# A change to a kernel

A Trainium2 kernel in raw Bass. Each change is traced through the code before it is run; then its result is given, and at the end why.

## The inputs

From the reference program:

~~~python
kernel_name = 'mk_gnn_ffn_d2_gnn_r8_84eec6'
~~~

The reference program's inputs, by name, type and shape:

~~~text
x: float32 [6250, 256]
src: int32 [100000]
dst: int32 [100000]
edge_attr_64: float32 [100000, 64]
L0_gnn_W1: float32 [256, 256]
L0_gnn_b1: float32 [256]
L0_gnn_g1: float32 [256]
L0_gnn_be1: float32 [256]
L0_gnn_W2: float32 [256, 256]
L0_gnn_b2: float32 [256]
L0_gnn_g2: float32 [256]
L0_gnn_be2: float32 [256]
L0_gnn_W3: float32 [256, 256]
L0_gnn_b3: float32 [256]
L0_gnn_g3: float32 [256]
L0_gnn_be3: float32 [256]
L0_ffn_Wr: float32 [256, 8]
L0_ffn_br: float32 [8]
L0_ffn_ln_g: float32 [8, 256]
L0_ffn_ln_b: float32 [8, 256]
L0_ffn_W1: float32 [8, 256, 1024]
L0_ffn_b1: float32 [8, 1024]
L0_ffn_W2: float32 [8, 1024, 256]
L0_ffn_b2: float32 [8, 256]
L1_gnn_W_fc: float32 [256, 256]
L1_gnn_W_e: float32 [64, 256]
L1_gnn_attn_h: float32 [8, 32]
L1_gnn_attn_e: float32 [8, 32]
L1_gnn_attn_t: float32 [8, 32]
L1_gnn_bias: float32 [8, 32]
L1_ffn_attention_mask: float32 [8, 1, 1, 512]
L1_ffn_wr: float32 [256, 1]
L1_ffn_br: float32 [1]
L1_ffn_w1: float32 [256, 1024]
L1_ffn_b1: float32 [1024]
L1_ffn_w2: float32 [1024, 256]
L1_ffn_b2: float32 [256]
~~~

## The kernel

This version passes the check below. Parts that the changes do not touch are left out, as marked.

~~~python
import math
from contextlib import ExitStack
import concourse.bass as bass
from concourse import mybir
import numpy as np
F32 = mybir.dt.float32
BF16 = mybir.dt.bfloat16
I32 = mybir.dt.int32
ALU = mybir.AluOpType
ACT = mybir.ActivationFunctionType
AX = mybir.AxisListType
P = 128
N = 6250
E = 100000
F = 256
# ... lines 16 to 21 left out
G = 8
ITERS = -(-(ET + NT - 1) // (2 * G))
NPAIR = ITERS * 2 * G
AG = 2 * G
GROUPS = NPAIR // AG
# ... lines 27 to 31 left out
HEADS = 8
# ... lines 33 to 36 left out
HC = HID // P
# ... lines 38 to 43 left out
    def next(self):
        self.base += 1
        return self.base
# ... lines 47 to 79 left out
def wait_earlier(eng, sem, d, k, each):
    if not isinstance(d, int):
# ... lines 82 to 87 left out
def _build(nc, t, out, top):
    uses = {}
    def sb(name, shape, dt=F32, ctx=top):
        uses[name] = uses.get(name, 0) + 1
        return ctx.enter_context(nc.sbuf_tensor(f"{name}_{uses[name]}", shape, dt))
# ... lines 93 to 105 left out
    def dram(name, shape, dt=F32):
        return nc.dram_tensor(name, shape, dt, kind="Internal").ap()
    ps = [top.enter_context(nc.psum_tensor(f"ps{i}", [P, 512], F32)) for i in range(8)]
# ... lines 109 to 122 left out
    DUMMY = (EXPERTS - 1) * REGION + MT
# ... lines 124 to 136 left out
    HROW = HD + 1
    HCOLS = HEADS * HROW
# ... lines 139 to 141 left out
    ee_table = dram("ee_table", [P, NPAIR * HEADS])
# ... lines 143 to 146 left out
    onehot_ready, aggregated, added = sem("onehot_ready"), sem("aggregated"), sem("added")
# ... lines 148 to 177 left out
    def in_registers(eng, row, most):
        return nc.values_load_multi_w_load_instructions(row, [eng.engine], min_val=0, max_val=most,
# ... lines 180 to 202 left out
        for _ in range(3):
# ... lines 204 to 239 left out
    def edge_tables():
        with ExitStack() as ctx, PhaseSems() as sem:
# ... lines 242 to 249 left out
            mm = sb("mm", [P, 2, ETB], F32, ctx)
# ... lines 251 to 276 left out
            rows = (E - full) // P
            rest = E - full - rows * P
            block = nc.Block()
            with block as block:
# ... lines 281 to 296 left out
                def _(sp):
                    sp.wait_ge(padded.h, 2)
                    for k, a in enumerate((t["src"], t["dst"])):
                        sp.dma_start(edges_i[:, 0:lastb, k, :], a[0:full].rearrange("(b p l) -> p b l", p=P, l=P)).then_inc(edges_in.h, 16)
                        sp.dma_start(edges_i[0:rows, lastb, k, :], a[full:full + rows * P].rearrange("(p l) -> p l", l=P)).then_inc(edges_in.h, 16)
                        sp.dma_start(edges_i[rows:rows + 1, lastb, k, P - rest:P], a[E - rest:E].rearrange("(p l) -> p l", p=1)).then_inc(edges_in.h, 16)
# ... lines 303 to 437 left out
    def degrees():
        LO = 8
        HI = P // LO
        GROUPS8 = NPAIR // G
# ... lines 442 to 445 left out
        with ExitStack() as ctx, PhaseSems() as sem:
            crossed = sb("crossed", [P, GROUPS8 * LO * G], BF16, ctx)
            digits = crossed[:].bitcast(F32)
            dst_i = digits[:, 0:NPAIR].bitcast(I32)
            hi_i = digits[:, NPAIR:2 * NPAIR].bitcast(I32)
            hi_f = digits[:, 2 * NPAIR:3 * NPAIR]
# ... lines 452 to 455 left out
            hi_b = sb("hi_b", [P, NPAIR], BF16, ctx)
            lo_b = sb("lo_b", [P, NPAIR], BF16, ctx)
# ... lines 458 to 473 left out
            with nc.Block() as block:
# ... lines 475 to 481 left out
                def _(g):
# ... lines 483 to 491 left out
                    g.tensor_scalar(change[:, :, 1:AG + 1], differs[:, 0:NPAIR].rearrange("p (n j) -> p n j", j=AG), 1.0, -BIG, ALU.min, ALU.mult).then_inc(change_set.h, 1)
                    g.wait_ge(change_set.h, 2)
                @block.vector
                def _(v):
                    v.tensor_copy(dst_i, pdl[:, 0:NPAIR])
# ... lines 497 to 502 left out
                    v.scalar_tensor_tensor(lo_b[:], hi_f, -float(LO), pdl[:, 0:NPAIR], ALU.mult, ALU.add)
                    v.drain()
                    def mark(h):
                        lo, hi = (FILL * f for f in HALVES[h])
                        for part, hot, many in ((hi_b, hot_hi, HI), (lo_b, hot_lo, LO)):
                            for j in range(many):
                                op = v.tensor_scalar(hot[:, lo:hi, j * G:(j + 1) * G], part[:, lo * G:hi * G].rearrange("p (g n) -> p g n", n=G), float(j), None, ALU.is_equal)
# ... lines 510 to 554 left out
                def _(pe):
# ... lines 556 to 570 left out
                    for n in range(G):
                        mm = pe.matmul(ps[7][0:GROUPS8, n:n + 1], drow_f[:, 0:NPAIR].rearrange("p (g n) -> p n g", n=G)[:, n, :], ones[0:1, 0:1], start=True, stop=True)
# ... lines 573 to 596 left out
    class NodeNorm:
# ... lines 598 to 628 left out
        def rows(self, v, src, dst, d, ready):
# ... lines 630 to 671 left out
    class EdgeTerms:
        def __init__(self, sem):
# ... lines 674 to 678 left out
            self.terms = part(NPAIR * HEADS).rearrange("p (n e) -> p n e", e=HEADS)
            self.rows = part(2 * G * EDIM).rearrange("p (h j c) -> p h j c", h=2, j=G)
# ... lines 681 to 692 left out
        def load(self, sp, i, h):
            first_edges = in_registers(sp, prow[1:2, bass.ds((2 * i + h) * G, G)], E - P)
            sp.wait_ge(self.turned.h, 2 * i + h + 1)
            for b in range(G):
                sp.dma_start(self.rows[:, h, b, :], t["edge_attr_64"][bass.ds(first_edges[b], P), :]).then_inc(self.landed[h].h, 16)
        def store(self, sp):
            sp.wait_ge(self.stored.h, 2 * ITERS + 2)
            sp.dma_start(ee_table, self.terms.rearrange("p n e -> p (n e)")).then_inc(self.done.h, 16)
        def vector(self, v):
            for s in (self.turned, self.kept, self.multiplied, self.stored):
                v.sem_inc(s.h, 2)
            v.wait_ge(self.weights_in.h, 16 * 3)
            v.memset(self.weights, 0.0).then_inc(v_step.h, 1)
            v.tensor_tensor(self.we, self.we, self.attn, ALU.mult).then_inc(v_step.h, 1)
            v_step.next()
            v.wait_ge(v_step.h, v_step.next())
            for j in range(2):
                r = slice(j * EDIM, (j + 1) * EDIM)
                v.tensor_reduce(self.weights[r, j * HEADS:(j + 1) * HEADS], self.we[r, :].rearrange("p (h d) -> p h d", d=HD), AX.X, ALU.add).then_inc(self.weights_set.h, 1)
        def out(self, h):
            return ps[3][:, h * G * HEADS:(h + 1) * G * HEADS]
        def keep(self, a, i, h):
            a.wait_ge(self.turned.h, 2 * i + h + 1 + 2)
            a.wait_ge(self.multiplied.h, 2 * i + h + 1)
            a.activation(self.turned_rows[:, h].rearrange("p j n -> p (j n)"), ps[2][:], ACT.Copy).then_inc(self.kept.h, 1)
            a.wait_ge(self.multiplied.h, 2 * i + h + 1 + 2)
            a.activation(self.terms[:, bass.ds((2 * i + h) * G, G), :], self.out(h).rearrange("p (j e) -> p j e", e=HEADS), ACT.Copy).then_inc(self.stored.h, 1)
        def turn(self, pe, q, i, h):
            pe.wait_ge(self.landed[h].h, 16 * G * (i + 1))
            pe.wait_ge(self.kept.h, q + 2)
            for j in range(G // 2):
                mm = pe.transpose(ps[2][:, j * P:(j + 1) * P], self.rows[:, h, 2 * j:2 * j + 2, :].rearrange("p a c -> p (a c)"), ident[:])
            mm.then_inc(self.turned.h, 1)
        def multiply(self, pe, q, h):
            pe.wait_ge(self.kept.h, q + 1 + 2)
            pe.wait_ge(self.stored.h, q + 2)
            for j in range(G // 2):
                mm = pe.matmul(self.out(h)[:, j * 2 * HEADS:(j + 1) * 2 * HEADS], self.turned_rows[:, h, j, :], self.weights, start=True, stop=True)
            mm.then_inc(self.multiplied.h, 1)
    def first_table():
        STEP = 4
        CHUNKS = [(lo, min(lo + STEP, NT)) for lo in range(0, NT, STEP)]
        with ExitStack() as ctx, PhaseSems() as sem:
            scale = sb("scale0", [P, NT], F32, ctx)
            offset = sb("offset0", [P, NT], F32, ctx)
            scale_ready, rows_set, rows_scaled, rows_kept = sem("scale_ready"), sem("rows_set0"), sem("rows_scaled0"), sem("rows_kept0")
            with nc.Block() as block:
                @block.sync
                def _(sp):
                    both = 0
                    for n, (lo, hi) in enumerate(CHUNKS):
                        if hi - lo > 1:
                            both += 1
                        sp.wait_ge(rows_set.h, both)
                        sp.wait_ge(rows_scaled.h, n + 1)
                        sp.dma_start(tables[0][lo * P:hi * P, :].rearrange("(d p) f -> p d f", p=P), acc[:, lo:hi, :]).then_inc(rows_kept.h, 16)
                    sp.wait_ge(rows_kept.h, 16 * len(CHUNKS))
                @block.vector
                def _(v):
                    v.tensor_tensor(scale[:], x_rstd[:], dinv[:], ALU.mult)
                    v.drain()
                    v.scalar_tensor_tensor(offset[:], x_mean[:], -1.0, scale[:], ALU.mult, ALU.mult).then_inc(scale_ready.h, 1)
                    v.drain()
                    for lo, hi in CHUNKS:
                        for d in range(lo + (hi - lo) // 2, hi):
                            op = v.tensor_scalar(acc[:, d, 0:F], feat[:, d, :], scale[:, d:d + 1], offset[:, d:d + 1], ALU.mult, ALU.add)
                        op.then_inc(rows_scaled.h, 1)
                @block.scalar
                def _(a):
                    a.wait_ge(scale_ready.h, 1)
                    for lo, hi in CHUNKS:
                        if hi - lo > 1:
                            for d in range(lo, lo + (hi - lo) // 2):
                                op = a.activation(acc[:, d, 0:F], feat[:, d, :], ACT.Identity, bias=offset[:, d:d + 1], scale=scale[:, d:d + 1])
                            op.then_inc(rows_set.h, 1)
            x_loaded.base += 32
    first_table()
    opening.close()
    def gcn():
        HALVES = 2 * ITERS
# ... lines 773 to 780 stand in the diff
            done = sb("done_tile", [P, F + 4], F32, ctx)
            turned_y = sb("turned_y", [P, FC, P], F32, ctx)
            turned_u = sb("turned_u", [3, P], F32, ctx)
            spare = shared[:, NT * (F + 1):NT * (F + 1) + 7 * FC * F].rearrange("p (m c f) -> p m c f", c=FC, f=F)
            w, w1_t, scaled_t, mix_t, mix = spare[:, 0:3], spare[:, 3], spare[:, 4], spare[:, 5], spare[:, 6]
            coef = sb("coef", [3, F], F32, ctx)
            b_rows = sb("b_rows", [1, 3, F], F32, ctx)
            pick_b = sb("pick_b", [1, 3], F32, ctx)
            bn = sb("bn", [P, FC, NT, 6], F32, ctx)
            mv = sb("bn_mv", [P, FC, 2], F32, ctx)
            var = sb("bn_var", [P, FC], F32, ctx)
            rstd = sb("bn_rstd", [P, FC], F32, ctx)
            tmp = sb("bn_tmp", [P, FC], F32, ctx)
            v_col = sb("v_col", [P, FC], F32, ctx)
            lhs3 = sb("lhs3", [P, FC, 3], F32, ctx)
            blank = sb("blank", [P, CLEAR, FX], F32, ctx)
            place_in = sb("blank_place", [P, 2, CLEAR], F32, ctx)
            zeros_out = sem("zeros_out")
            mark_step = sem("gcn_mark_step")
            edges = EdgeTerms(sem)
            w_in, pick_set, w1_turned, w1_kept = sem("gcn_w_in"), sem("pick_set"), sem("w1_turned"), sem("w1_kept")
            y_ready, t_ready = sem("y_ready"), sem("t_ready")
            table_kept, y_turned, y_kept, h_ready, h_seen, x_in = (sem(n) for n in ("table_kept", "y_turned", "turned_y_kept", "h_ready", "h_seen", "x_in"))
            affine_set, mixed, mix_kept = (sem(n) for n in ("affine_set", "mixed", "mix_kept"))
# ... lines 805 to 814 stand in the diff
                    if i < LAG:
                        first(i)
            def placed_tile(eng, j):
                return in_registers(eng, order_i[0:1, bass.ds(j, 1)], NT - 1)[0]
            with nc.Block() as block:
                @block.gpsimd
                def _(g):
                    for k in range(3):
                        if k > 0:
                            g.wait_ge(table_kept.h, 16 * NT * k)
                        for n in range(NPAIR):
                            if k > 0 or n >= RING:
                                g.wait_ge(aggregated.h, (k * NPAIR + n - RING) // 2 + 1)
                            g.indirect_dma_start(rows[:, n % RING, :], None, tables[k % 2],
                                                 bass.IndirectOffsetOnAxis(ap=psrc[:, n:n + 1], axis=0)).then_inc(row_sem[n % RING].h, 16)
                @block.sync
                def _(sp):
                    for k in range(3):
                        sp.dma_start(w[:, k], t[f"L0_gnn_W{k + 1}"].rearrange("(c p) n -> p c n", p=P)).then_inc(w_in.h, 16)
                        sp.dma_start(b_rows[:, k, :], t[f"L0_gnn_b{k + 1}"].rearrange("(a f) -> a f", a=1)).then_inc(w_in.h, 16)
                    with nc.allow_non_contiguous_dma("vectors of 256 features onto partitions"):
                        for k in range(3):
                            for j, name in enumerate(("g", "be", "b")):
                                sp.dma_start(vecs[:, k, j, :], t[f"L0_gnn_{name}{k + 1}"].rearrange("(c p) -> p c", p=P)).then_inc(w_in.h, 16)
                    edges.load_weights(sp)
                    def keep_rows(k, j):
                        d = placed_tile(sp, j)
                        sp.wait_ge(t_ready.h, k * NT + j + 1)
                        sp.dma_start(tables[(k + 1) % 2][bass.ds(d * P, P), :], rows_of(acc, d)).then_inc(table_kept.h, 16)
                    def load_x(j):
                        d = placed_tile(sp, j)
                        sp.wait_ge(y_ready.h, 2 * NT + j + 1)
                        sp.dma_start(acc[:, bass.ds(d, 1), 0:F].rearrange("p a f -> p (a f)"), x_padded[bass.ds(d * P, P), :]).then_inc(x_in.h, 16)
                    for i in range(LAG + 1):
                        for h in range(2):
                            edges.load(sp, i, h)
                    for i in range(LAG + 1, ITERS):
                        for h in range(2):
                            edges.load(sp, i, h)
                        keep_rows(0, i - LAG - 1)
                    for j in range(ITERS - LAG - 1, NT):
                        keep_rows(0, j)
                    edges.store(sp)
                    sp.wait_ge(pick_set.h, 1)
                    def clear(m):
                        sp.dma_start(slot_rows[m * CLEAR * P:(m + 1) * CLEAR * P, :].rearrange("(p r) f -> p (r f)", p=P),
                                     blank[:].rearrange("p r f -> p (r f)")).then_inc(zeros_out.h, 16)
                    def keep_hot(i, half):
                        for h in range(2):
                            sp.wait_ge(onehot_ready.h, HALVES + 2 * i + h + 1)
                            sp.dma_start(hot_table[bass.ds(i, 1), :, h * G * P:(h + 1) * G * P].rearrange("a p f -> (a p) f"),
                                         hot[:, 2 * half + h].rearrange("p b n -> p (b n)")).then_inc(hot_kept[2 * half + h].h, 16)
                    def keep_and_clear(j):
                        keep_rows(1, j)
                        clear(j)
                    for i in range(LAG + 2):
                        keep_hot(i, i % 2)
                    keep_and_clear(0)
                    for i in range(LAG + 2, ITERS):
                        keep_hot(i, i % 2)
                        keep_and_clear(i - LAG - 1)
                    for j in range(ITERS - LAG - 1, NT):
                        keep_and_clear(j)
                    sp.dma_start(resid[NPAD:NPAD + P, :], blank[:, 0, 0:F]).then_inc(zeros_out.h, 16)
                    sp.wait_ge(x_kept.h, 16)
                    for j in range(NT):
                        load_x(j)
                        clear(NT + j)
                        if 2 * NT + j < CLEARS:
                            clear(2 * NT + j)
                    sp.wait_ge(edges.done.h, 16)
                    sp.wait_ge(zeros_out.h, 16 * (CLEARS + 1))
                    for u in range(4):
                        sp.wait_ge(hot_kept[u].h, 4 * HALVES)
                    sp.wait_ge(table_kept.h, 16 * 2 * NT)
                    sp.wait_ge(x_in.h, 16 * NT)
                @block.vector
                def _(v):
                    def add_pairs(k, i, h, tiles, pairs):
                        q = 2 * i + h
                        for b in pairs:
                            row = rows_of(acc, tiles[b])
# ... lines 897 to 903 stand in the diff
                        v.drain()
                        v.tensor_copy(done[:, F + 1:F + 4], u[:, 0:3])
                        v.tensor_scalar(done[:, 0:F + 1], rows_of(acc, d), dinv[:, bass.ds(d, 1)], None, ALU.mult).then_inc(y_ready.h, 1)
                        v.drain()
                        if k < 2:
                            v.tensor_copy(u[:, k:k + 1], done[:, F:F + 1])
                            v.tensor_scalar(rows_of(acc, d), done[:, 0:F + 1], dinv[:, bass.ds(d, 1)], None, ALU.mult).then_inc(t_ready.h, 1)
                    def stats(k, j):
                        at = bn[:, :, bass.ds(j, 1), :].rearrange("p c a s -> p c (a s)")
                        if k == 2:
                            d = placed_tile(v, j)
                            v.wait_ge(hidden_kept.h, j + 1)
                            for c in range(FC):
                                v.bn_stats(at[:, c], rows_of(feat, d)[:, c * P:(c + 1) * P])
                            return
                        v.wait_ge(h_ready.h, k * NT + j + 1)
                        for c in range(FC):
                            op = v.bn_stats(at[:, c], ps[1][:, c * P:(c + 1) * P])
                        op.then_inc(h_seen.h, 1)
                    def iteration(k, i, half, j):
                        tiles = node_tiles_of(v, 2 * i)
                        if j is not None:
                            take(k, j)
                        add_pairs(k, i, 0, tiles, range(0, G))
                        tiles = node_tiles_of(v, 2 * i + 1)
                        add_pairs(k, i, 1, tiles, range(0, G))
                        if j is not None:
                            stats(k, j)
                    def close_stats(k):
                        if k < 2:
                            v.wait_ge(h_seen.h, (k + 1) * NT + 1)
                        v.drain()
                        for c in range(FC):
                            v.bn_aggr(mv[:, c, :], bn[:, c].rearrange("p j s -> p (j s)"))
                        v.drain()
                        v.tensor_tensor(tmp[:], mv[:, :, 0], mv[:, :, 0], ALU.mult)
                        v.drain()
                        v.scalar_tensor_tensor(var[:], tmp[:], -float(NPAD - N) / N, mv[:, :, 1], ALU.mult, ALU.add)
                        v.drain()
                        v.tensor_scalar(var[:], var[:], float(NPAD) / N, EPS, ALU.mult, ALU.add)
                        v.drain()
                        roots[k].vector(v)
                        v.tensor_tensor(gain[:], rstd[:], vecs[:, k, 0, :], ALU.mult)
                        v.drain()
                        if k == 0:
                            v.scalar_tensor_tensor(tmp[:], mv[:, :, 0], float(NPAD) / N, vecs[:, k, 2, :], ALU.mult, ALU.add)
                            v.drain()
                            v.tensor_tensor(tmp[:], tmp[:], gain[:], ALU.mult)
                        else:
                            v.scalar_tensor_tensor(tmp[:], mv[:, :, 0], float(NPAD) / N, gain[:], ALU.mult, ALU.mult)
                        v.drain()
                        v.tensor_tensor(shift[:], vecs[:, k, 1, :], tmp[:], ALU.subtract)
                        v.drain()
                    def mix_next(k):
                        if k == 1:
                            v.wait_ge(mix_kept.h, 1)
                        for c in range(FC):
                            v.tensor_scalar(scaled_t[:, c, :], (w1_t if k == 0 else mix_t)[:, c, :], gain[:, c:c + 1], None, ALU.mult)
                        v.tensor_tensor(tmp[:], gain[:], vecs[:, k, 2, :], ALU.mult)
                        v.drain()
                        v.tensor_tensor(shift[:], shift[:], tmp[:], ALU.add)
                        v.drain()
                        v.tensor_copy(lhs3[:, :, 0], shift[:])
                        if k == 1:
                            v.tensor_tensor(lhs3[:, :, 1], v_col[:], gain[:], ALU.mult)
                        v.drain()
                        v.nop().then_inc(affine_set.h, 1)
                    v.sem_inc(h_seen.h, 1)
                    v.memset(pick_b[:, 0:2], 0.0)
                    v.memset(pick_b[:, 2:3], 1.0)
                    v.memset(blank[:], 0.0)
                    v.drain()
                    for r in range(CLEAR):
                        v.tensor_scalar(place_in[:, 0, r:r + 1], u_cols[:, 0, 3:4], float(CLEAR), float(r), ALU.mult, ALU.add)
                    for over in range(1, CLEAR):
                        v.drain()
                        v.tensor_scalar(place_in[:, 1, :], place_in[:, 0, :], float(P), -float(P), ALU.is_ge, ALU.mult)
                        v.drain()
                        v.tensor_tensor(place_in[:, 0, :], place_in[:, 0, :], place_in[:, 1, :], ALU.add)
                    v.drain()
                    v.tensor_scalar(blank[:, :, NODE], place_in[:, 0, :], float(NPAD), None, ALU.add)
                    v.memset(lhs3[:], 0.0).then_inc(pick_set.h, 1)
                    edges.vector(v)
                    v.wait_ge(w_in.h, 16 * 15)
                    for k in range(3):
                        def first(i):
                            if i == 0 and k > 0:
                                close_stats(k - 1)
                                mix_next(k - 1)
                        iterations(v, k, first, iteration)
                        take(k, NT - 1)
                        stats(k, NT - 1)
                    close_stats(2)
                @block.scalar
                def _(a):
                    def mark(k, q, u):
                        n = k * HALVES + q
                        if not isinstance(n, int) or n >= 4:
                            a.wait_ge(aggregated.h, (n - 3) * G // 2)
                        if not isinstance(n, int) or n >= 2:
                            a.wait_ge(onehot_ready.h, n - 1)
                        if not isinstance(n, int) and k == 1 or isinstance(n, int) and HALVES + 4 <= n < 2 * HALVES + 4:
                            a.wait_ge(hot_kept[u].h, (n - HALVES - u) * 4)
                        cols = q if not isinstance(q, int) else q % HALVES
                        for b in range(G):
                            op = a.activation(hot[:, u, b, :], iota_f[:], ACT.Abs, bias=pdl[:, bass.ds(cols * G + b, 1)], scale=-1.0)
                        op.then_inc(mark_step.h, 1)
                        a.wait_ge(mark_step.h, n + 1)
                        a.activation(hot[:, u], hot[:, u], ACT.Relu, bias=ones[:, 0:1], scale=-1.0).then_inc(onehot_ready.h, 1)
                    def keep_turned(k, j):
                        a.wait_ge(y_turned.h, k * NT + j + 1)
                        if k > 0:
                            a.activation(turned_u[:], ps[0][0:3, F:F + P], ACT.Copy)
                        a.activation(turned_y[:], ps[0][:, 0:F].rearrange("p (c n) -> p c n", c=FC), ACT.Copy).then_inc(y_kept.h, 1)
                    def keep_hidden(j):
                        d = placed_tile(a, j)
                        a.wait_ge(h_ready.h, 2 * NT + j + 1)
                        a.activation(rows_of(feat, d), ps[1][:, 0:F], ACT.Copy).then_inc(hidden_kept.h, 1)
                    def post_last(k):
                        keep_turned(k, NT - 1)
                        if k == 2:
                            keep_hidden(NT - 1)
                    a.wait_ge(w1_turned.h, 1)
                    a.activation(w1_t.rearrange("p c n -> p (c n)"), ps[0][:], ACT.Copy).then_inc(w1_kept.h, 1)
                    def iteration(k, i, half, j):
                        if k < 2 or not isinstance(i, int) or i < ITERS - 1:
                            mark(k, 2 * i + 2, (2 * half + 2) % 4)
                        if k == 0:
                            edges.keep(a, i, 0)
                        if j is not None:
                            keep_turned(k, j)
                        if k < 2 or not isinstance(i, int) or i < ITERS - 1:
                            mark(k, 2 * i + 3, (2 * half + 3) % 4)
                        if k == 0:
                            edges.keep(a, i, 1)
                        if j is not None and k == 2:
                            keep_hidden(j)
                    mark(0, 0, 0)
                    mark(0, 1, 1)
                    for k in range(3):
                        def first(i):
                            if k > 0 and i == 1:
                                roots[k - 1].scalar(a)
                                a.wait_ge(mixed.h, k)
                                if k == 1:
                                    a.activation(v_col[:], ps[3][:, 0:FC], ACT.Copy)
                                    a.activation(mix_t.rearrange("p c n -> p (c n)"), ps[1][:], ACT.Copy)
                                else:
                                    a.wait_ge(edges.done.h, 16)
                                a.activation(coef[:], ps[2][0:3, 0:F], ACT.Copy)
                                a.activation(mix.rearrange("p c n -> p (c n)"), ps[0][:], ACT.Copy).then_inc(mix_kept.h, 1)
                        iterations(a, k, first, iteration)
                        post_last(k)
                    roots[2].scalar(a)
                @block.tensor
                def _(pe):
                    def aggregate(k, i, half, h, pairs):
                        q = 2 * i + h
                        pe.wait_ge(onehot_ready.h, k * HALVES + q + 1)
                        for b in pairs:
# ... lines 1064 to 1073 stand in the diff
                        pe.wait_ge(y_ready.h, k * NT + j + 1)
                        for c in range(FC):
                            op = pe.transpose(ps[0][:, c * P:(c + 1) * P], done[:, c * P:(c + 1) * P], ident[:])
                        if k > 0:
                            op = pe.transpose(ps[0][0:3, F:F + P], done[:, F + 1:F + 4], ident[:])
                        op.then_inc(y_turned.h, 1)
                    def hidden(k, j):
                        m = w[:, 0] if k == 0 else mix
                        pe.wait_ge(y_kept.h, k * NT + j + 1)
                        if k == 2 and not (isinstance(j, int) and j == 0):
                            pe.wait_ge(hidden_kept.h, j)
                        elif k == 2:
                            pe.wait_ge(h_seen.h, 2 * NT + 1)
                        else:
                            pe.wait_ge(h_seen.h, k * NT + j + 1)
                        for o in range(FC):
                            if k > 0:
                                pe.matmul(ps[1][:, o * P:(o + 1) * P], coef[:, o * P:(o + 1) * P], turned_u[:], start=True, stop=False)
                            for c in range(FC):
                                mm = pe.matmul(ps[1][:, o * P:(o + 1) * P], m[:, c, o * P:(o + 1) * P], turned_y[:, c, :], start=(k == 0 and c == 0), stop=(c == FC - 1))
                        mm.then_inc(h_ready.h, 1)
                    def iteration(k, i, half, j):
                        if k == 0:
                            edges.turn(pe, 2 * i, i, 0)
                        aggregate(k, i, half, 0, range(0, G // 2))
                        if j is not None:
                            turn_done(k, j)
                        aggregate(k, i, half, 0, range(G // 2, G))
                        if k == 0:
                            edges.multiply(pe, 2 * i, 0)
                            edges.turn(pe, 2 * i + 1, i, 1)
                        aggregate(k, i, half, 1, range(0, G // 2))
                        if j is not None:
                            hidden(k, j)
                        aggregate(k, i, half, 1, range(G // 2, G))
                        if k == 0:
                            edges.multiply(pe, 2 * i + 1, 1)
                    def mix_next(k):
                        pe.wait_ge(affine_set.h, k + 1)
                        pe.wait_ge(y_kept.h, (k + 1) * NT)
                        pe.wait_ge(h_seen.h, (k + 1) * NT + 1)
                        wn = w[:, k + 1]
                        for c in range(FC):
                            for m in range(FC):
                                pe.matmul(ps[0][:, c * F:(c + 1) * F], scaled_t[:, m, c * P:(c + 1) * P], wn[:, m, :], start=(m == 0), stop=(m == FC - 1))
                        if k == 0:
                            for o in range(FC):
                                for m in range(FC):
                                    pe.matmul(ps[1][:, o * F:(o + 1) * F], wn[:, m, o * P:(o + 1) * P], scaled_t[:, m, :], start=(m == 0), stop=(m == FC - 1))
                            for o in range(FC):
                                for m in range(FC):
                                    pe.matmul(ps[3][:, o:o + 1], wn[:, m, o * P:(o + 1) * P], shift[:, m:m + 1], start=(m == 0), stop=(m == FC - 1))
                        pe.matmul(ps[2][0:3, 0:F], pick_b[:], b_rows[:, k + 1, :], start=True, stop=False)
                        for m in range(FC):
                            mm = pe.matmul(ps[2][0:3, 0:F], lhs3[:, m, :], wn[:, m, :], start=False, stop=(m == FC - 1))
                        mm.then_inc(mixed.h, 1)
                        pe.wait_ge(mix_kept.h, k + 1)
                    pe.wait_ge(w_in.h, 16 * 15)
                    pe.wait_ge(pick_set.h, 1)
                    for c in range(FC):
                        for m in range(FC):
                            mm = pe.transpose(ps[0][:, m * F + c * P:m * F + (c + 1) * P], w[:, 0, c, m * P:(m + 1) * P], ident[:])
                    mm.then_inc(w1_turned.h, 1)
                    pe.wait_ge(w1_kept.h, 1)
                    pe.wait_ge(edges.weights_set.h, 2)
                    for k in range(3):
                        def first(i):
                            if k > 0 and i == 1:
                                mix_next(k - 1)
                            if k > 0 and i == LAG - 1:
                                pe.wait_ge(added.h, k * NPAIR + LAG * 2 * G)
                        if k > 0:
                            pe.wait_ge(added.h, k * NPAIR)
                        iterations(pe, k, first, iteration)
                        turn_done(k, NT - 1)
                        hidden(k, NT - 1)
    gcn()
    acc = acc[:, :, 0:F]
    w1 = shared[:].rearrange("p (e c n) -> p e c n", e=EXPERTS, c=FC)
    w1_in, w2_in = sem("w1_in"), sem("w2_in")
# ... lines 1154 to 1160 left out
    def route():
        CHUNKS = [(0, 4), (4, 9), (9, 17), (17, 27), (27, 38), (38, NT)]
# ... lines 1163 to 1175 left out
        with ExitStack() as ctx, PhaseSems() as sem:
# ... lines 1177 to 1223 left out
            with nc.Block(no_gpsimd_drain=True) as block:
# ... lines 1225 to 1263 left out
                def _(v):
# ... lines 1265 to 1293 left out
                    def over_e(x):
                        return x.rearrange("p (d a) -> p d a", a=1).to_broadcast([P, x.shape[1], EXPERTS])
                    def over_d(x, n):
                        return x.rearrange("p (a e) -> p a e", a=1).to_broadcast([P, n, x.shape[1]])
# ... lines 1298 to 1473 left out
                def _(pe):
# ... lines 1475 to 1488 left out
                    def logit(e, n):
                        pe.wait_ge(z_kept.h, e + 1)
                        at = (e - CHUNKS[n][0]) * EXPERTS
                        for c in range(FC):
                            mm = pe.matmul(logit_banks[n % 2][:, at:at + EXPERTS], lhs[:, e % 2, c, :], wr[:, c, :], start=(c == 0), stop=(c == FC - 1))
                        mm.then_inc(routed.h, 1)
                    def rank(n):
# ... lines 1496 to 1498 left out
                        def of_bank(at):
                            return rank_bank[:, at:at + flat].rearrange("p (e d) -> p e d", e=EXPERTS)
# ... lines 1501 to 1530 left out
    def experts():
        with ExitStack() as ctx:
# ... lines 1533 to 1561 left out
            with nc.Block(no_gpsimd_drain=True) as block:
                @block.sync
                def _(sp):
                    def load(k, par):
                        row = in_registers(sp, tile_row_i[0:1, bass.ds(k, 1)], DUMMY * P)[0]
                        sp.dma_start(xt[:, par, :], slot_rows[bass.ds(row, P), :]).then_inc(xt_in[par].h, 16)
# ... lines 1568 to 1591 left out
                def _(v):
# ... lines 1593 to 1598 left out
                    def know_slots(k, par):
                        row, gates = xt[:, par, :], slot_gate[:, bass.ds(k, 1)]
                        v.wait_ge(xt_in[par].h, (k - par) * 8 + 16)
                        v.tensor_scalar(gates, row[:, TOP:TOP + 1], tile_expert[:, bass.ds(k, 1)], row[:, LEAD:LEAD + 1], ALU.is_equal, ALU.mult)
                        v.tensor_copy(slot_node[:, bass.ds(k, 1)], row[:, NODE:NODE + 1])
                        v.drain()
                        v.tensor_tensor(gates, gates, row[:, SECOND:SECOND + 1], ALU.add).then_inc(slots_known.h, 1)
# ... lines 1606 to 1615 left out
                    def hold(k, par):
                        e = v.value_load(tile_expert_i[0:1, bass.ds(k, 1)], min_val=0, max_val=EXPERTS - 1)
                        if not isinstance(k, int) or k >= 2:
# ... lines 1619 to 1664 left out
                def _(pe):
# ... lines 1666 to 1670 left out
                    def up(k, par):
                        pe.wait_ge(held_ready.h, k + 1)
                        pe.wait_ge(x_scaled.h, k + 1)
                        if not isinstance(k, int) or k >= 2:
# ... lines 1675 to 1713 left out
    SHARES = [(0, 3), (3, 9), (9, 17), (17, 27), (27, 38), (38, NT)]
# ... lines 1715 to 1807 left out
    def attend():
        RGROUPS = 3
        with ExitStack() as ctx:
            rows = sb("rows", [P, RGROUPS, AG, HCOLS], F32, ctx)
            hot = sb("hot", [P, 4, AG, P], F32, ctx)
# ... lines 1813 to 1859 left out
            def there(n):
                return not isinstance(n, int) or n < GROUPS
            with nc.Block() as block:
                @block.sync
                def _(sp):
                    for n in range(GROUPS):
# ... lines 1866 to 1877 left out
                        sp.dma_start(hot[:, u].rearrange("p j n -> p (j n)"), hot_table[n]).then_inc(hot_in[u].h, 16)
                @block.gpsimd
                def _(g):
                    for n in range(NPAIR):
# ... lines 1882 to 1884 left out
                        g.indirect_dma_start(rows[:, u, b, :], None, attn_table,
                                             bass.IndirectOffsetOnAxis(ap=psrc[:, n:n + 1], axis=0)).then_inc(rows_in[u].h, 16)
                @block.vector
                def _(v):
                    def heads(n):
                        return rows[:, n % RGROUPS].rearrange("p j (e d) -> p j e d", d=HROW)
# ... lines 1891 to 1924 left out
                    def node_maxima(n, beside):
# ... lines 1926 to 1928 left out
                        got = ps[1][:, 0:3 * AG * (HEADS + 1)].rearrange("p (j k e) -> p j e k", k=3, e=HEADS + 1)
                        v.tensor_reduce(run_best[:], got[:, :, 0:HEADS, :], AX.X, ALU.add)
                        v.tensor_scalar(unmet[:].rearrange("p (j a) -> p j a", a=1), got[:, :, HEADS:HEADS + 1, 0], BIG, -BIG, ALU.mult, ALU.add)
# ... lines 1932 to 1966 left out
                    def shrink_sums(q, tiles):
                        row = rows_of(sums, tiles[0]).rearrange("p (e d) -> p e d", d=HROW)
                        v.wait_ge(shrink_ready.h, q + 1)
                        v.tensor_tensor(row, row, shrink.rearrange("p (e a) -> p e a", a=1).to_broadcast([P, HEADS, HROW]), ALU.mult)
                    def add_sum(q, tiles, b):
                        row = rows_of(sums, tiles[b])
                        if b % 2 == 0:
                            v.wait_ge(summed.h, 8 * q + b // 2 + 1)
                        op = v.tensor_tensor(row, row, ps[4 + b % 4][:, 0:HCOLS], ALU.add)
# ... lines 1976 to 2032 left out
                def _(a):
# ... lines 2034 to 2036 left out
                    def weigh(n, u):
# ... lines 2038 to 2043 left out
                        a.activation(rows[:, n % RGROUPS].rearrange("p j (e d) -> p j e d", d=HROW)[:, :, :, HD], below_pos[:], ACT.Exp, scale=-1.0).then_inc(weighed.h, 1)
                    def expand_changes(n):
                        if isinstance(n, int) and n == 0:
# ... lines 2047 to 2065 left out
                def _(pe):
# ... lines 2067 to 2070 left out
                    def turn_marks(n, u, half):
                        if half == 0:
                            pe.wait_ge(hot_in[u].h, (n - u) * 4 + 16)
                        if not isinstance(n, int) or n > 0 or half > 0:
                            pe.wait_ge(marks_kept.h, 2 * n + half)
                        for b in range(G):
                            mm = pe.transpose(turned_marks[:, b * P:(b + 1) * P], upper(hot[:])[:, u, G * half + b, :], ident_b[:])
                        mm.then_inc(marks_turned.h, 1)
                    def spread_terms(n, u):
                        tiles = node_tiles_of(pe, n, AG)
                        if not isinstance(n, int) or n > 0:
# ... lines 2082 to 2090 left out
                    def meet(n, u):
                        pe.wait_ge(cand_set.h, n + 1)
                        for b in range(AG):
                            mm = pe.matmul(ps[1][:, 3 * b * (HEADS + 1):3 * (b + 1) * (HEADS + 1)].rearrange("p (k e) -> p k e", k=3),
                                           upper(hot[:])[:, u, b, :], upper(cand[:])[:, :, b, :], start=True, stop=True)
# ... lines 2096 to 2102 left out
                    def sum_pairs(q, u, pairs):
                        for b in pairs:
# ... lines 2105 to 2108 left out
                            mm = pe.matmul(ps[4 + b % 4][:, 0:HCOLS], hot[:, u, b, :], rows[:, q % RGROUPS, b, :], start=True, stop=True)
# ... lines 2110 to 2155 left out
    def feed_forward():
        with ExitStack() as ctx:
            SHARES = [(b * ONE, (b + 1) * ONE) for b in range(BLOCKS)]
# ... lines 2159 to 2161 left out
            def later(at, n=NT):
                return late[:, at * NT:at * NT + n]
# ... lines 2164 to 2208 left out
            with nc.Block() as block:
# ... lines 2210 to 2246 left out
                def _(v):
                    def close_rows(b, piece=None):
                        lo, hi = piece or SHARES[b]
                        at, many = lo - SHARES[b][0], hi - lo
                        ahead = b == 0 and lo == 0
                        heads = sums[:, lo:hi].rearrange("p t (h d) -> p t h d", d=HROW)
                        rows, share = acc[:, lo:hi, :], den[:, lo:hi]
# ... lines 2254 to 2261 left out
                        v.tensor_tensor(rows.rearrange("p t (h d) -> p t h d", d=HD), (first_rows if ahead else rows).rearrange("p t (h d) -> p t h d", d=HD),
                                        heads[:, :, :, 0:HD], ALU.add)
                        v.drain()
                        if not ahead:
                            v.tensor_tensor(rows, rows, bias[:].rearrange("p (t f) -> p t f", t=1).to_broadcast([P, many, F]), ALU.add)
# ... lines 2267 to 2272 left out
                        for d in range(lo, hi):
                            v.tensor_scalar(stage[:, b % 2, at + d - lo, :], acc[:, d, :], mean[:, d:d + 1], rstd[:, d:d + 1], ALU.subtract, ALU.mult).then_inc(rows_ready.h, 1)
                        v.drain()
                        z, prod = stage[:, b % 2, at:at + many], sums[:, lo:hi, 0:F]
                        v.tensor_tensor(rows, rows, z, ALU.add)
# ... lines 2278 to 2428 left out
                def _(pe):
# ... lines 2430 to 2438 left out
                    def up(b, n, c, j):
                        at = b * 2 * HC + n
                        if at >= 2:
                            pe.wait_ge(up_act.h, at - 1)
# ... lines 2443 to 2506 left out
_OUT = ((N, F), "float32")
def kernel(**inputs):
# ... lines 2509 to 2514 left out
    for name, value in inputs.items():
        a = _np.ascontiguousarray(value)
        arrays[f"in_{name}_dram"] = a
        tensors[name] = nc.dram_tensor(f"in_{name}_dram", a.shape, _mybir.dt.from_np(a.dtype), kind="ExternalInput").ap()
    shape, dtype = _OUT
    out = nc.dram_tensor("out_0_dram", shape, _mybir.dt.from_np(_np.dtype(dtype)), kind="ExternalOutput").ap()
# ... lines 2521 to 2523 left out
~~~

## The check

Each version is built for the chip and then run in the instruction-level simulator with its race detector on. The run must end, and the outputs must be finite and agree with the reference within bounds. A version can fail by a data race, a semaphore race, a deadlock, NaN or inf, wrong values, a read of memory that it has not written, or a refusal by the build. The simulator fills memory that was never written with NaN and refuses most reads of bytes that still belong to an earlier tile. The race detector takes semaphore waits and drains, with what follows from them, as order. Queue order serves between TensorE's matmuls and transposes, except in the row-tile case below; on another engine it does not order a compute instruction's write after an earlier compute instruction's read, whatever the distance. It also counts as data races, when nothing orders them, two engines on one PSUM bank and 32-partition quadrant, reads included; two matmuls from different row tiles of one tiling mode into one bank and quadrant; and two Pool instructions in which different Q7 cores both read or both write the same 16 partitions, the cores being counted from each operand's start partition. A wait on an engine's compute instruction covers its earlier compute instructions. Most reads of SBUF or PSUM bytes last written under another tensor's name are refused, padding included.

## Change 1, to the kernel above

~~~diff
--- before.py
+++ after.py
@@ -773,8 +773,6 @@
         CLEAR = 4
         CLEARS = (DUMMY + 2) // CLEAR
         LAG = 4
-        FOUR = [4 + b % 4 for b in range(2 * G)]
-        SIX = [2 + b for b in (0, 1, 2, 3, 4, 5, 0, 1, 2, 3, 4, 0, 1, 2, 3, 5)]
         with ExitStack() as ctx, PhaseSems() as sem:
             rows = sb("rows", [P, RING, TROW], F32, ctx)
             hot = sb("hot", [P, 4, G, P], F32, ctx)
@@ -805,10 +803,15 @@
             hidden_kept = sem("hidden_kept")
             hot_kept = [sem(f"hot_kept{u}") for u in range(4)]
             roots = [Rsqrt(var[:], rstd[:], tmp[:]) for _ in range(3)]
-            def banks(k, i):
-                return FOUR if k == 0 or (isinstance(i, int) and i < LAG) else SIX
-            def used_before(cycle, at):
-                return next(n for n in range(1, 2 * G + 1) if cycle[(at - n) % (2 * G)] == cycle[at])
+            def places(k, i):
+                return 4 if k == 0 or i < LAG else 6 if k == 1 else 12
+            def product(k, i, s):
+                m = (2 * G * i + s) % places(k, i)
+                if places(k, i) == 4:
+                    return ps[4 + m][:, 0:F + 1]
+                if k == 1:
+                    return ps[2 + m][:, 0:F + 1]
+                return ps[2 + m % 6][:, m // 6 * F:(m // 6 + 1) * F]
             def iterations(eng, k, first, body):
                 for i in range(ITERS):
                     body(k, i, i % 2, i - LAG if i >= LAG else None)
@@ -897,7 +900,9 @@
                             v.drain()
                             if b % 2 == 0:
                                 v.wait_ge(aggregated.h, (k * NPAIR + q * G + b) // 2 + 1)
-                            v.tensor_tensor(row, row, ps[banks(k, i)[h * G + b]][:, 0:F + 1], ALU.add).then_inc(added.h, 1)
+                            got = product(k, i, h * G + b)
+                            width = got.shape[1]
+                            v.tensor_tensor(row[:, 0:width], row[:, 0:width], got, ALU.add).then_inc(added.h, 1)
                     def take(k, j):
                         d = placed_tile(v, j)
                         u = u_cols[:, bass.ds(d, 1), :].rearrange("p a e -> p (a e)")
@@ -1064,10 +1069,10 @@
                             s = h * G + b
                             slot = half * 2 * G + s
                             pe.wait_ge(row_sem[slot].h, 8 * (k * ITERS + i - half + 2))
-                            cycle = banks(k, i)
-                            if not (isinstance(i, int) and i == 0 and s < 4):
-                                pe.wait_ge(added.h, k * NPAIR + q * G + b + 1 - used_before(cycle, s))
-                            mm = pe.matmul(ps[cycle[s]][:, 0:F + 1], hot[:, 2 * half + h, b, :], rows[:, slot, :], start=True, stop=True)
+                            if i > 0 or s >= 4:
+                                pe.wait_ge(added.h, k * NPAIR + q * G + b + 1 - places(k, i))
+                            into = product(k, i, s)
+                            mm = pe.matmul(into, hot[:, 2 * half + h, b, :], rows[:, slot, 0:into.shape[1]], start=True, stop=True)
                             if b % 2:
                                 mm.then_inc(aggregated.h, 1)
                     def turn_done(k, j):
~~~

### Trace

1. Hunks in order.
- Hunk 1 removes `FOUR` and `SIX`, the 16-entry bank cycles.
- Hunk 2 replaces `banks` and `used_before` with `places(k, i)` (4, 6 or 12) and `product(k, i, s)`, an AP into ps[4..7], ps[2..7], or half a bank of ps[2..7].
- Hunk 3 makes VectorE's `add_pairs` read `product(...)` and add only its width, 257 or 256 columns, into `row`. `added` still rises by 1 per pair.
- Hunk 4 changes TensorE's wait on `added` to "pair number + 1 - places", and writes `into` with `rows[:, slot, 0:into.shape[1]]`. `aggregated` is unchanged.

2. Are the names and types sound? `iterations` passes Python integers, so `i < LAG` and the modulo are plain arithmetic. G is 8, so 2*G is 16 and pair number n in layer k is 16i+s, equal to `q * G + b`. No printed line in `gcn` still uses `banks`, `used_before`, `FOUR` or `SIX`. The half-bank slice has bounds 0:256 or 256:512, within one 2 KiB bank of 512 fp32. Both matmul operands are SBUF fp32 and the output is 256 or 257 columns. VectorE has only one PSUM input. These are legal.

3. Layer 0, all i: places is 4, m = s % 4, banks ps[4..7].
- At i=0, s=0..3 there is no wait. At s=4 the wait is added >= 4+1-4 = 1, so pair 0 has been added before ps[4] is rewritten.
- At i=3, s=15 (n=63) the wait is added >= 60, which covers pair 59 in the same bank ps[7].
- ps[2] and ps[3] stay with the edge terms. The bank reuse is ordered by that `added` wait.

4. Start of layers 1 and 2: `if i > 0 or s >= 4` skips the wait for s=0..3 at i=0. Does anything order those writes after the previous layer's reads? `if k > 0: pe.wait_ge(added.h, k * NPAIR)` stands before `iterations`, and every add of the earlier layer is counted there. That line closes it.

5. Layer 1, i >= 4: places is 6.
- n=64: m = 64 % 6 = 4, bank ps[6], wait added >= NPAIR+59. The older tenant of ps[6] under the four-bank scheme is pair 62, so 59 alone would not cover it. However `first(3)` has already waited for added >= k*NPAIR + 4*16, all 64 pairs.
- n=70: m=4 again, wait added >= NPAIR+65, so pair 64 has been read.
- Mid-layer n=325: m=1, ps[3], wait for 320, covering pair 319, whose m is 1.
The ring holds exactly one outstanding product per bank. ps[2] and ps[3] are also used by `mix_next`, but that runs at i=1 and ends with `pe.wait_ge(mix_kept.h, k + 1)`, before i=4.

6. Could the waits deadlock? VectorE waits for `aggregated` by pairs: the add of pair n-6 needs the matmul of n-5 at most, which TensorE issued before n. With 12 places the distance is greater. No cycle arises here.

7. Width 256 in layer 2: column F of `acc` no longer receives sums after i=3. `take(2, j)` still reads `rows_of(acc, d)` with 257 columns, but column F was written by layer 1's `take` and is finite. Its result goes to `done[:, F]`, which is copied to `u` only under `if k < 2`. `turn_done` transposes `done[:, 0:F]` and `done[:, F+1:F+4]`. The stale column reaches nothing in layer 2's output.

8. Layer 2, i >= 4: places is 12, bank `2 + m % 6`, half `m // 6`. Pairs n and n+6 therefore share a bank in different halves. Take i=6, base n=96: 96 % 12 = 0.
- s=0: m=0, ps[2], columns 0:256.
- s=6 (n=102): m=6, ps[2], columns 256:512.
- The wait for n=102 is added >= 2*NPAIR + 102 + 1 - 12 = 2*NPAIR + 91, covering pairs up to 90.
VectorE's read of pair 96 in ps[2] needs only `aggregated` for pairs 96 and 97. The bytes are disjoint, but the bank and all four quadrants are the same. The PSUM page of the Trainium skill says a TensorE write and a VectorE read on one bank and quadrant collide, even at disjoint columns.

9. Does some other wait order matmul 102 after the read of pair 96?
- `turn_done(2, 2)` runs on TensorE after s=3 and waits for y_ready >= 2*NT+3. VectorE raises that in `take`, at the head of iteration 6, before `add_pairs`. It proves the adds through pair 95 only. It does close s=4 and s=5, whose bank partners are pairs 94 and 95.
- For s=6 the partner is 96, added after that `take`.
- `row_sem` comes from gathers, which wait on `aggregated`, a TensorE count. `onehot_ready` comes from ScalarE `mark`, which waits on `aggregated`, on `hot_kept` and on itself. None depends on `added`.
- `hidden` waits on `y_kept` and `hidden_kept`, both ScalarE products of earlier TensorE work and `take`.
Nothing orders the read of pair 96 against matmul 102. The same holds at s=7..15, and in the last iteration.

10. The converse direction: VectorE's read of 96 waits for matmul 97 to be counted, not 102, so it is not ordered after matmul 102 either. The pair is open both ways.

11. Does `start=True` spoil the other half's value? It clears has_written bits over the bank, not data, and each product is a single matmul, so no partial sum is lost. Values would be right without the collision.

12. Weighing: layers 0 and 1 keep one product per bank with a covering wait. In layer 2 from i=4 on, the 12-deep ring lets TensorE write one half of a bank while VectorE reads the other, and the `added` wait lags six pairs behind what bank safety needs. The missing order exists on every schedule. Nothing earlier in the kernel appears broken. The forecast is a race report for a PSUM bank conflict between `add_pairs` and `aggregate` in the third layer.

Verdict before the run: it fails with a data race (chance of passing: 4 in 100).

### Result

The version failed with a data race.

~~~text
PsumBankConflict: PSUM bank conflict (core 0): PE WRITE(ps6) and the earlier DVE READ(ps6) both use PSUM bank 6, partitions 0-31, and nothing orders them: the earlier instruction is DVE instruction #2586 and engine PE is only synchronized with DVE instructions through #2585.
Prior Instruction I-41114 : DVE TensorTensor out=[dt.float32@shared_1_set:R[DVE_tmp_41119][[16384, 128], [1, 256]]] in=[dt.float32@shared_1_set:R[DVE_tmp_41119][[16384, 128], [1, 256]], dt.float32@ps6_set:[[512, 128], [1, 256]]] op=AluOpType.add  update:S[added]++1
Current Instruction I-64436 :  PE Matmult wait:S[added]>=1723 out=[dt.float32@ps6_set+256:[[512, 128], [1, 256]]] in=[dt.float32@rows_1_set+1542:[[8224, 128], [1, 256]], dt.float32@hot_1_set+768:[[4096, 128], [1, 128]]] start_tensor_calc=True stop_tensor_calc=True tile_size=(128, 128) tile_position=(0, 0) 
~~~

## Trying a fix

Steps 8 and 9 found this. `rows` offset 1542 is slot 6, so PE writes n=70 at i=4; 1723 = 2*832+59 stops before pair 64, DVE's #2586 in `ps6`. A repair needs bank-wide order; adjacent halves keep twelve places, whereas a six-pair wait alone would lose them.

~~~diff
--- before.py
+++ after.py
@@ -812,5 +812,5 @@
                 if k == 1:
                     return ps[2 + m][:, 0:F + 1]
-                return ps[2 + m % 6][:, m // 6 * F:(m // 6 + 1) * F]
+                return ps[2 + m // 2][:, m % 2 * F:(m % 2 + 1) * F]
             def iterations(eng, k, first, body):
                 for i in range(ITERS):
@@ -1071,5 +1071,8 @@
                             pe.wait_ge(row_sem[slot].h, 8 * (k * ITERS + i - half + 2))
                             if i > 0 or s >= 4:
-                                pe.wait_ge(added.h, k * NPAIR + q * G + b + 1 - places(k, i))
+                                behind = places(k, i)
+                                if behind == 12:
+                                    behind -= 1 - b % 2
+                                pe.wait_ge(added.h, k * NPAIR + q * G + b + 1 - behind)
                             into = product(k, i, s)
                             mm = pe.matmul(into, hot[:, 2 * half + h, b, :], rows[:, slot, 0:into.shape[1]], start=True, stop=True)
~~~

Both halves are written before `aggregated` lets VectorE read either. The even matmul n waits through pair n-11, the later of the bank's two old tenants, so every bank read precedes the next write. At i=4 the wait in `first(3)` covers the four-bank tenants. The second `start=True` clears bits, not data. The remaining risk is a fault elsewhere from the narrower columns or the greater distance, such as a hidden dependence on `added`; the printed waits show none. Chance of passing: 92 in 100.

The patched version passed the check.

The pass bears out that a bank-wide wait cures the race and that the switch at i=4 and the 256-column products hold in the simulator. It settles nothing about the chip. The extra pair waited for when `b` is even is needed, since n-11 is the bank's later tenant; up to twelve products can still be outstanding. "2*832+59" rests on `ET` and `NT`, both left out: 832 and i=4 are likely, not printed. `TROW`, on which slot 6 rests, is left out too, but `hot` offset 768 in the message gives u=0 and `b` = 6 by the printed shape of `hot`, so s=6 with i even.

## Why change 1 failed

The PSUM page of the Trainium skill, like the check's text, counts bank and quadrant, not bytes. Before the change each bank held one product, and `used_before(cycle, s)` made TensorE wait for that bank's last reader. By that page a chip is harmed too where the two accesses meet in time: disjoint columns still raise `PSUM_COLLISION`, and the colliding read mostly gets wrong data.

The trace in hindsight. Steps 8 and 9 decided it, and their numbers recount: n=102 waits for 91, covering pair 90, and `turn_done(2, 2)` proves adds only through pair 95. The worked case at i=6 is later than the reported one, likely n=70 against pair 64. Step 9 leaves out s=0..3 of i=6: n=96 waits for 85, while its bank partner is pair 90, so those are open as well. The failing run settles that nothing else covers the reported read. Steps 4 to 7, on layer changes, widths and deadlock, and step 11, on `start=True`, agree with the pass of the patched version, which keeps the rings of layers 0 and 1, the narrow product and two products to a bank.

To carry over. When a PSUM ring is deepened by putting two products in one bank, check each TensorE write against VectorE's last read of any column of that bank and quadrant, not only of the same bytes.
